# A change to a kernel

A Trainium2 kernel in Tile. Each change is traced through the code before it is run; then its result is given, and at the end why.

## The inputs

The reference program's inputs, by name, type and shape:

~~~text
x: float32 [1, 256, 64, 64]
L0_conv_Wq: float32 [256, 256]
L0_conv_Wk: float32 [256, 256]
L0_conv_Wv: float32 [256, 256]
L0_conv_Wout: float32 [256, 768]
L0_conv_bout: float32 [256]
L1_conv_w_in: float32 [256, 256]
L1_conv_b_in: float32 [256]
L1_conv_dw_w: float32 [256, 1, 3, 3]
L1_conv_dw_b: float32 [256]
L1_conv_ln_g: float32 [256]
L1_conv_ln_b: float32 [256]
L1_conv_w_off: float32 [256, 144]
L1_conv_b_off: float32 [144]
L1_conv_w_mask: float32 [256, 72]
L1_conv_b_mask: float32 [72]
L1_conv_w_out: float32 [256, 256]
L1_conv_b_out: float32 [256]
L1_conv_bn_g: float32 [256]
L1_conv_bn_b: float32 [256]
L1_conv_bn_mean: float32 [256]
L1_conv_bn_var: float32 [256]
L2_attn_wq_w: float32 [256, 256]
L2_attn_wq_b: float32 [256]
L2_attn_wk_w: float32 [256, 256]
L2_attn_wk_b: float32 [256]
L2_attn_wv_w: float32 [256, 256]
L2_attn_wv_b: float32 [256]
L2_attn_wo_w: float32 [256, 256]
L2_attn_wo_b: float32 [256]
L2_attn_wg_w: float32 [1, 1024]
L2_attn_wg_b: float32 [1]
L2_attn_kv_norm_scale: float32 [1, 8, 1, 32, 32]
L2_attn_qk_norm_scale: float32 [1, 8, 1]
L2_ffn_router_w: float32 [8, 256]
L2_ffn_w1: float32 [8, 256, 256]
L2_ffn_b1: float32 [8, 256]
L2_ffn_w2: float32 [8, 256, 256]
L2_ffn_b2: float32 [8, 256]
L3_attn_Wq: float32 [256, 256]
L3_attn_bq: float32 [256]
L3_attn_Wk: float32 [256, 256]
L3_attn_bk: float32 [256]
L3_attn_Wv: float32 [256, 256]
L3_attn_bv: float32 [256]
L3_ffn_Wg: float32 [256, 8]
L3_ffn_bg: float32 [8]
L3_ffn_W1: float32 [8, 256, 1024]
L3_ffn_b1: float32 [8, 1024]
L3_ffn_W2: float32 [8, 1024, 256]
L3_ffn_b2: float32 [8, 256]
~~~

## The kernel

This version passes the check below. Parts that the changes do not touch are left out, as marked.

~~~python
from contextlib import ExitStack
import numpy as np
import concourse.bass as bass
import concourse.tile as tile
from concourse import mybir
from concourse.masks import make_identity
F32 = mybir.dt.float32
BF16 = mybir.dt.bfloat16
I32 = mybir.dt.int32
AF = mybir.ActivationFunctionType
ALU = mybir.AluOpType
AX = mybir.AxisListType
PSUM = bass.MemoryType.PSUM
DRAM = bass.MemoryType.DRAM
P = 128
C = 256
HW = 64
N = HW * HW
NT = N // P
NB = 512
NBLK = N // NB
TPB = NB // P
NH = 8
D = C // NH
NE = 8
PT = 9
GP = NH * PT
PADW = HW + 2
# ... lines 29 to 34 stand in the diff
for _name, _n in [
    ("bout0", 2), ("dw_w", 18), ("dw_b", 2), ("ln_g", 2), ("ln_b", 2), ("b_out", 2), ("bn_g", 2), ("bn_b", 2), ("bn_mean", 2),
    ("bn_var", 2), ("f2_b1", 2 * NE), ("bq3", 2), ("bk3", 2), ("f3_b1", 8 * NE),
]:
    PP[_name] = slice(_at, _at + _n)
    _at += _n
NPP = _at
PR = {}
_at = 0
# ... lines 44 to 46 left out
]:
    PR[_name] = slice(_at, _at + _n)
    _at += _n
NPR = _at
def bc(ap, axis, n):
    ap = ap.unsqueeze(axis)
    shape = list(ap.shape)
    shape[axis] = n
    return ap.to_broadcast(shape)
class Net:
    def __init__(self, tc, A):
        self.tc, self.nc, self.A = tc, tc.nc, A
        self.w = {}
    def constants(self, pool):
        nc = self.nc
        self.ident = pool.tile([P, P], F32, tag="ident", name="ident")
        make_identity(nc, self.ident)
        self.ones_row = pool.tile([1, P], F32, tag="ones_row", name="ones_row")
        nc.gpsimd.memset(self.ones_row, 1.0)
# ... lines 66 to 71 stand in the diff
                                channel_multiplier=1, compare_op=ALU.is_ge, fill=0.0)
        nc.gpsimd.affine_select(out=self.grp, in_=self.grp, pattern=[[8, 16], [0, 8]], base=7,
                                channel_multiplier=-1, compare_op=ALU.is_ge, fill=0.0)
        self.pp = pool.tile([P, NPP], F32, tag="pp", name="pp")
        nc.sync.dma_start(out=self.pp, in_=self.A["pp"])
    def weights(self, pool, names):
        for i, name in enumerate(names):
            src = self.A[name].rearrange("(k p) n -> p k n", p=P)
            w = pool.tile(list(src.shape), F32, tag=name, name=name)
            eng = self.nc.sync if i % 2 == 0 else self.nc.scalar
            eng.dma_start(out=w, in_=src)
            self.w[name] = w
    def late_weights(self, pool):
        self.pr = pool.tile([P, NPR], F32, tag="pr", name="pr")
        self.nc.scalar.dma_start(out=self.pr, in_=self.A["pr"].partition_broadcast(P))
    def par(self, name, i=0, n=1):
        at = PP[name].start + i
        return self.pp[:, at : at + n]
    def row(self, name):
        return self.pr[:, PR[name]]
    def mm(self, out, pairs):
        for i, (lhsT, rhs) in enumerate(pairs):
            self.nc.tensor.matmul(out, lhsT, rhs, start=(i == 0), stop=(i == len(pairs) - 1))
    def rstd(self, pool, var, eps, tag):
        nc = self.nc
        r = pool.tile(list(var.shape), F32, tag=tag, name=tag)
        nc.vector.tensor_scalar_add(r, var, eps)
        nc.scalar.activation(r, r, AF.Sqrt)
        nc.vector.reciprocal(r, r)
# ... lines 101 to 113 stand in the diff
            mean = pool.tile([P, 2], F32, tag="mean", name="gn_mean")
            nc.vector.tensor_copy(mean, mean_ps)
            dev = pool.tile([P, 2], F32, tag="dev", name="gn_dev")
            nc.vector.tensor_sub(dev, mv[:, :, 0], mean)
            nc.vector.tensor_mul(dev, dev, dev)
# ... lines 119 to 128 stand in the diff
        st = pool.tile([P, n, 6], F32, tag="ln_st", name="ln_st")
        mv = pool.tile([P, n, 2], F32, tag="ln_mv", name="ln_mv")
        for i in range(n):
            nc.vector.bn_stats(st[:, i, :], x[:, i, :])
            nc.vector.bn_aggr(mv[:, i, :], st[:, i, :])
        r = self.rstd(pool, mv[:, :, 1], eps, "ln_rstd")
        for i in range(n):
            nc.vector.tensor_scalar(out[:, i, :], x[:, i, :], mv[:, i, 0:1], r[:, i : i + 1], ALU.subtract, ALU.mult)
    def to_channels(self, ps_pool, tag, src, dst):
        nc = self.nc
        for k in range(2):
            ps = ps_pool.tile([P, NB], F32, tag=tag, name="tr_ps")
            for i in range(TPB):
                nc.tensor.transpose(ps[:, i * P : (i + 1) * P], src[:, i, k * P : (k + 1) * P], self.ident)
            if k == 0:
# ... lines 144 to 259 stand in the diff
        nc.vector.tensor_mul(bn_s, bn_s, self.par("bn_g", 0, 2))
        bn_t = pool.tile([P, 2], F32, tag="bn_t", name="bn_t")
        nc.vector.tensor_sub(bn_t, self.par("b_out", 0, 2), self.par("bn_mean", 0, 2))
# ... lines 263 to 269 stand in the diff
            with tc.tile_pool(name="l1", bufs=1) as pool:
                y = pool.tile([P, 2, 2, HROWS, PADW], F32, tag="y", name="l1_y")
                nc.gpsimd.memset(y[:, :, 0, 0, :], 0.0)
# ... lines 273 to 282 stand in the diff
                    tc.tile_pool(name="l1w", bufs=2) as wp,
                    tc.tile_pool(name="l1_ps", bufs=1, space=PSUM) as ps,
                ):
                    self.layer1_near(y, t, xd, far, vpool, dpool, wp, ps)
            with tc.If(nc.values_load(far[0:1, 0:1]) > 0), tc.tile_pool(name="l1x", bufs=1) as pool:
                xc = pool.tile([P, 2, N], F32, tag="x", name="l1_x")
                nc.sync.dma_start(out=xc, in_=xd.rearrange("m p n -> p m n"))
                self.layer1_any(xc, t)
    def layer1_near(self, y, t, xd, far, pool, dpool, wp, ps):
# ... lines 292 to 296 left out
        for at in (0, VW - 2):
            edge = vt[at : at + 2].rearrange("a b c -> (a b c)").rearrange("(p k) -> p k", p=P)
            nc.scalar.dma_start(out=edge, in_=zero[:, : edge.shape[1]])
            nc.scalar.dma_start(out=vt[2 : HW + 2, at : at + 2, :].rearrange("a b c -> a (b c)"), in_=zero[:HW, :])
        for b in range(NBLK):
            vs = wp.tile([P, TPB, C], F32, tag="vs", name="l1_v", bufs=1)
            for i in range(0, TPB, 2):
                p = ps.tile([P, 2, C], F32, tag="f", name="l1_v_ps", bufs=2)
                for j in range(2):
                    r = b * TPB + i + j
                    for kt in range(2):
                        for h in range(2):
                            nc.tensor.matmul(p[h * HW : (h + 1) * HW, j, :], y[:, kt, h, r + 1, 1 : HW + 1],
                                             w["w_in1"][:, kt, :], start=(kt == 0), stop=(kt == 1))
                nc.vector.tensor_add(vs[:, i : i + 2, :], p, bc(self.row("b_in"), 1, 2))
            for h in range(2):
                r0 = HH * h + b * TPB + 2
                nc.sync.dma_start(out=vt[2 : HW + 2, r0 : r0 + TPB, :], in_=vs[h * HW : (h + 1) * HW])
# ... lines 315 to 333 left out
    def near_block(self, b, xd, t, y, vks, chunk, spare, bn_s, bn_t, wp, ps):
        nc, w = self.nc, self.w
        R = TPB
        f = [ps.tile([P, 2, C], F32, tag="f", name="l1_f_ps", bufs=2) for i in range(2)]
        for m in range(2):
            for tap in range(PT):
                ky, kx = tap // 3, tap % 3
                s = wp.tile([P, R, 2, HW], F32, tag="tap", name="l1_tap", bufs=3)
                src = y[:, m, :, R * b + ky : R * b + ky + R, kx : kx + HW].rearrange("p h r x -> p r h x")
# ... lines 343 to 350 left out
        st = wp.tile([P, R, 6], F32, tag="st", name="l1_st")
        mv = wp.tile([P, R, 2], F32, tag="mv", name="l1_mv")
# ... lines 353 to 395 left out
        for kx in range(3):
            ks = slice(kx * K3, (kx + 1) * K3)
            tmp = wp.tile([P, R, 2, 3, K3], F32, tag="tmp", name="l1_tmp", bufs=1) if kx else None
# ... lines 399 to 401 left out
            if kx:
                part = tx[:, :, kx : kx + 2].rearrange("p r d e q -> p r (d e q)")
# ... lines 404 to 406 left out
        for dy in range(5):
            ts = [term(dy - ky, ky) for ky in range(3) if 0 <= dy - ky < 3]
# ... lines 409 to 417 left out
        for i in range(2):
# ... lines 419 to 421 left out
            acc = ps.tile([P, 2, 2, P], F32, tag="acc", name="l1_acc_ps", bufs=2)
            for j in range(2):
                r = 2 * i + j
                for dy in range(5):
                    at = r + dy
                    vk = vks[2 * b + at // 2][:, :, at % 2, :].rearrange("p d (g c) -> p d g c", c=D)
                    pr = wp.tile([P, 5, NH, D], F32, tag="pr", name="l1_pr", bufs=3)
# ... lines 429 to 440 left out
            for m in range(2):
# ... lines 442 to 445 left out
                xs = sx[:, m, :, 2 * i : 2 * i + 2].rearrange("p h r x -> p r h x")
# ... lines 447 to 471 left out
                inside = tpool.tile([1, PADW + 1, PADW], F32, tag="inside", name="inside", bufs=1)
# ... lines 473 to 479 left out
                        ps = ps_t.tile([P, 2, C], F32, tag="ps", name="pt_ps")
# ... lines 481 to 495 left out
        with tc.tile_pool(name="l1a_tok", bufs=4, space=PSUM) as ps:
# ... lines 497 to 510 left out
        base = pool.tile([P, 2, T4, GP], F32, tag="base", name="base")
        nc.vector.tensor_copy(base, base_i.rearrange("p c t g q -> p c t (g q)"))
        g_i = pool.tile([P, NH, PT], I32, tag="g_i", name="g_i")
        nc.gpsimd.iota(g_i, pattern=[[1, NH], [0, PT]], base=0, channel_multiplier=0)
# ... lines 515 to 542 left out
                pos = wp.tile([P, 2, T4, GP], F32, tag="pos", name="pos")
# ... lines 544 to 557 left out
                at = wp.tile([P, T4, GP], F32, tag="at", name="at")
# ... lines 559 to 579 left out
                acc = wp.tile([P, T4, C], F32, tag="acc", name="acc", bufs=2)
# ... lines 581 to 615 left out
            self.tc.tile_pool(name="st", bufs=3) as pool,
# ... lines 617 to 624 left out
        with tc.tile_pool(name="a2", bufs=1) as pool:
            ctxt = pool.tile([P, NT, C], F32, tag="ctxt", name="ctxt")
            sim = pool.tile([P, NT, NH], F32, tag="sim", name="sim")
            gate = pool.tile([P, NT, NH], F32, tag="gate", name="gate")
# ... lines 629 to 689 left out
                tmp = wp.tile([P, TPB, 2 * C], F32, tag="tmp", name="a2_tmp", bufs=1)
# ... lines 691 to 695 left out
                sq = wp.tile([P, TPB, 2 * C], F32, tag="tmp", name="a2_sq", bufs=1)
                nc.scalar.activation(sq, kv, AF.Square)
                ss = wp.tile([P, TPB, 2 * NH], F32, tag="ss", name="a2_ss")
# ... lines 699 to 721 left out
                    before = wp.tile([P, 2, P], F32, tag="before", name="a2_before")
# ... lines 723 to 762 left out
            one = pool.tile([NH, 1], F32, tag="one", name="a2s_one")
# ... lines 764 to 787 left out
    def top2(self, pool, lg):
        nc = self.nc
        S = [P, NT, NE]
        it_i = pool.tile([P, NE], I32, tag="it_i", name="it_i")
        nc.gpsimd.iota(it_i, pattern=[[1, NE]], base=0, channel_multiplier=0)
# ... lines 793 to 795 left out
        for r in range(2):
            m = pool.tile([P, NT], F32, tag=f"m{r}", name=f"top_m{r}")
            nc.vector.tensor_reduce(m, lg, AX.X, ALU.max)
            key = pool.tile(S, F32, tag="key", name="top_key")
# ... lines 800 to 822 left out
    def moe(self, t, L, hidden, residual):
# ... lines 824 to 827 left out
        with (
            tc.tile_pool(name=f"f{L}", bufs=1) as pool,
            tc.tile_pool(name=f"f{L}e", bufs=2) as ep,
        ):
# ... lines 832 to 835 left out
            with (
                tc.tile_pool(name=f"f{L}n", bufs=2) as wp,
                tc.tile_pool(name=f"f{L}n_ps", bufs=2, space=PSUM) as ps,
            ):
                for b in range(NBLK):
                    tiles = slice(b * TPB, (b + 1) * TPB)
# ... lines 842 to 847 left out
                    for i in range(TPB):
                        at = slice((b * TPB + i) * P, (b * TPB + i + 1) * P)
# ... lines 850 to 855 left out
            with (
                tc.tile_pool(name=f"f{L}h", bufs=2) as hp,
                tc.tile_pool(name=f"f{L}_ps1", bufs=3, space=PSUM) as ps1,
                tc.tile_pool(name=f"f{L}_ps2", bufs=3, space=PSUM) as ps2,
# ... lines 860 to 884 left out
    def attn3(self, t):
        nc, tc, w = self.nc, self.tc, self.w
        wq = w["w_qkv3"]
        with tc.tile_pool(name="a3", bufs=1) as pool:
# ... lines 889 to 891 left out
            with (
                tc.tile_pool(name="a3n", bufs=2) as wp,
                tc.tile_pool(name="a3n_ps", bufs=2, space=PSUM) as ps,
            ):
                for b in range(NBLK):
                    cols = slice(b * NB, (b + 1) * NB)
# ... lines 898 to 909 left out
            with (
                tc.tile_pool(name="a3w", bufs=2) as wp,
                tc.tile_pool(name="a3_pss", bufs=3, space=PSUM) as ps_s,
                tc.tile_pool(name="a3_pst", bufs=2, space=PSUM) as ps_t,
                tc.tile_pool(name="a3_pso", bufs=2, space=PSUM) as ps_o,
            ):
                for b in range(NBLK):
                    qT = wp.tile([P, 2, NB], F32, tag="qT", name="a3_qT")
                    for m in range(2):
                        p = ps_s.tile([P, NB], F32, tag="s", name="a3_q_ps")
                        self.mm(p, [(wq[:, kt, m * P : (m + 1) * P], nT[:, kt, b * NB : (b + 1) * NB]) for kt in range(2)])
                        nc.scalar.activation(qT[:, m, :], p, AF.Identity, bias=self.par("bq3", m))
                    for i in range(TPB):
                        ti = b * TPB + i
                        s = wp.tile([P, N], F32, tag="s", name="a3_s")
                        mx = wp.tile([P, NBLK], F32, tag="mx", name="a3_mx")
                        for j in range(NBLK):
                            cols = slice(j * NB, (j + 1) * NB)
                            p = ps_s.tile([P, NB], F32, tag="s", name="a3_s_ps")
                            self.mm(p, [(qT[:, m, i * P : (i + 1) * P], kT[:, m, cols]) for m in range(2)])
                            nc.vector.tensor_reduce(mx[:, j : j + 1], p, AX.X, ALU.max)
                            nc.scalar.copy(s[:, cols], p)
                        top = wp.tile([P, 1], F32, tag="top", name="a3_top")
                        nc.vector.tensor_reduce(top, mx, AX.X, ALU.max)
                        nc.vector.tensor_scalar_mul(top, top, -1.0 / 16.0)
                        tot = wp.tile([P, 1], F32, tag="tot", name="a3_tot")
                        nc.scalar.activation(s, s, AF.Exp, bias=top, scale=1.0 / 16.0, accum_out=tot)
                        nc.vector.reciprocal(tot, tot)
                        o = ps_o.tile([P, C], F32, tag="o", name="a3_o_ps")
                        for j in range(NBLK):
                            p = ps_t.tile([P, NB], F32, tag="t", name="a3_t_ps")
                            for kk in range(TPB):
                                at = j * NB + kk * P
                                nc.tensor.transpose(p[:, kk * P : (kk + 1) * P], s[:, at : at + P], self.ident)
                            sT = wp.tile([P, NB], F32, tag="sT", name="a3_sT", bufs=3)
                            nc.vector.tensor_copy(sT, p)
                            for kk in range(TPB):
                                nc.tensor.matmul(o, sT[:, kk * P : (kk + 1) * P], v[:, j * TPB + kk, :],
                                                 start=(j == 0 and kk == 0), stop=(j == NBLK - 1 and kk == TPB - 1))
                        nc.vector.scalar_tensor_tensor(t[:, ti, :], o, tot, t[:, ti, :], ALU.mult, ALU.add)
    def run(self, x, out):
        tc, nc = self.tc, self.nc
        with tc.tile_pool(name="const", bufs=1) as cpool, ExitStack() as left:
            image = ExitStack()
            ipool = image.enter_context(tc.tile_pool(name="img", bufs=1, side="right"))
            xc = ipool.tile([P, 2, N], F32, tag="xc", name="xc")
# ... lines 956 to 975 stand in the diff
            self.attn3(t)
            self.moe(t, 3, 1024, False)
            self.store(t, out)
def lay_out(i):
    i = {k: np.asarray(v) for k, v in i.items()}
    cat = np.concatenate
    cols = lambda a: a.reshape(-1, P).T
    w_om = cat([i["L1_conv_w_off"], i["L1_conv_w_mask"]], 1)
    b_om = cat([i["L1_conv_b_off"], i["L1_conv_b_mask"]])
# ... lines 985 to 991 stand in the diff
        "w_om1p": w_om[:, by_point],
        "w_out1": i["L1_conv_w_out"],
        "w_qkv2": cat([i["L2_attn_wq_w"].T, i["L2_attn_wk_w"].T, i["L2_attn_wv_w"].T], 1),
        "w_o2": i["L2_attn_wo_w"].T,
        "w_r2": i["L2_ffn_router_w"].T,
        "w_qkv3": cat([i["L3_attn_Wq"], i["L3_attn_Wk"], i["L3_attn_Wv"]], 1),
        "w_g3": i["L3_ffn_Wg"],
        "kvn_ed": i["L2_attn_kv_norm_scale"].reshape(NH, D, D).transpose(0, 2, 1).reshape(-1),
        "kvn_de": i["L2_attn_kv_norm_scale"].reshape(NH * D, D),
# ... lines 1001 to 1009 left out
    pp = {
        "bout0": cols(i["L0_conv_bout"]), "dw_w": dw, "dw_b": cols(i["L1_conv_dw_b"]),
        "ln_g": cols(i["L1_conv_ln_g"]), "ln_b": cols(i["L1_conv_ln_b"]), "b_out": cols(i["L1_conv_b_out"]),
        "bn_g": cols(i["L1_conv_bn_g"]), "bn_b": cols(i["L1_conv_bn_b"]),
        "bn_mean": cols(i["L1_conv_bn_mean"]), "bn_var": cols(i["L1_conv_bn_var"]),
        "f2_b1": cols(i["L2_ffn_b1"]), "bq3": cols(i["L3_attn_bq"]), "bk3": cols(i["L3_attn_bk"]),
        "f3_b1": cols(i["L3_ffn_b1"]),
    }
    a["pp"] = cat([pp[k] for k in PP], 1)
    pr = {
        "ln_g": i["L1_conv_ln_g"], "ln_b": i["L1_conv_ln_b"],
        "b_om": b_om, "b_omp": b_om[by_point],
        "b_qkv2": cat([i["L2_attn_wq_b"], i["L2_attn_wk_b"], i["L2_attn_wv_b"]]),
# ... lines 1023 to 1025 left out
    a["pr"] = cat([pr[k] for k in PR])
    return {k: np.ascontiguousarray(v) for k, v in a.items()}
def kernel(**inputs):
# ... lines 1029 to 1033 left out
    A = {}
    feed = {}
    for name, a in arrays.items():
        A[name] = nc.dram_tensor(f"in_{name}", a.shape, mybir.dt.from_np(a.dtype), kind="ExternalInput").ap()
# ... lines 1038 to 1043 left out
~~~

## The check

Each version is built for the chip and then run in the instruction-level simulator with its race detector on. The run must end, and the outputs must be finite and agree with the reference within bounds. A version can fail by a data race, a semaphore race, a deadlock, NaN or inf, wrong values, a read of memory that it has not written, or a refusal by the build. The simulator fills memory that was never written with NaN and refuses most reads of bytes that still belong to an earlier tile. Tile gives a tile its slot at its first write; tiles of one tag take their slots in the order in which the code first writes them, while other ready work may be reordered; a deadlock over slots is found when the kernel is built.

## Change 1, to the kernel above

~~~diff
--- before.py
+++ after.py
@@ -29,6 +29,10 @@
 HH = HW // 2
 HROWS = HH + 2
 VW = HW + 4
+WINS = (64, 32, 16)
+TR, TCOL = 8, 16
+WROWS = {64: 4, 32: 2, 16: 1}
+WCOLS = {64: 2, 32: 1, 16: 1}
 NPOS = 34 * P
 PP = {}
 _at = 0
@@ -66,6 +70,7 @@
         self.one = pool.tile([P, 1], F32, tag="one", name="one")
         nc.gpsimd.memset(self.one, 1.0)
         self.ones_col = self.one
+        self.mom = pool.tile([P, 2, 2], F32, tag="mom", name="mom")
         self.grp = pool.tile([P, 16, 8], F32, tag="grp", name="grp")
         nc.gpsimd.memset(self.grp, 0.125)
         nc.gpsimd.affine_select(out=self.grp, in_=self.grp, pattern=[[-8, 16], [0, 8]], base=0,
@@ -101,13 +106,20 @@
         return r
     def group_norm(self, x, dst):
         nc, tc = self.nc, self.tc
-        with tc.tile_pool(name="gn", bufs=1) as pool, tc.tile_pool(name="gn_ps", bufs=1, space=PSUM) as ps:
+        with tc.tile_pool(name="gn", bufs=1) as pool:
             mv = pool.tile([P, 2, 2], F32, tag="mv", name="gn_mv")
             for m in range(2):
                 st = pool.tile([P, NBLK, 6], F32, tag=f"st{m}", name="gn_st")
                 for j in range(NBLK):
                     nc.vector.bn_stats(st[:, j, :], x[:, m, j * NB : (j + 1) * NB])
                 nc.vector.bn_aggr(mv[:, m, :], st)
+            mean, r = self.group_scale(pool, mv)
+            for m in range(2):
+                for out, src in dst(m):
+                    nc.vector.tensor_scalar(out, src, mean[:, m : m + 1], r[:, m : m + 1], ALU.subtract, ALU.mult)
+    def group_scale(self, pool, mv):
+        nc, tc = self.nc, self.tc
+        with tc.tile_pool(name="gn_ps", bufs=1, space=PSUM) as ps:
             grp = self.grp.rearrange("p a b -> p (a b)")
             mean_ps = ps.tile([P, 2], F32, tag="mean", name="gn_mean_ps")
             self.mm(mean_ps, [(grp, mv[:, :, 0])])
@@ -119,10 +131,7 @@
             nc.vector.tensor_add(dev, dev, mv[:, :, 1])
             var_ps = ps.tile([P, 2], F32, tag="var", name="gn_var_ps")
             self.mm(var_ps, [(grp, dev)])
-            r = self.rstd(pool, var_ps, 1e-5, "gn_rstd")
-            for m in range(2):
-                for out, src in dst(m):
-                    nc.vector.tensor_scalar(out, src, mean[:, m : m + 1], r[:, m : m + 1], ALU.subtract, ALU.mult)
+            return mean, self.rstd(pool, var_ps, 1e-5, "gn_rstd")
     def layer_norm(self, pool, x, out, eps):
         nc = self.nc
         n = x.shape[1]
@@ -144,116 +153,343 @@
                 nc.scalar.copy(dst[:, k, :], ps)
             else:
                 nc.vector.tensor_copy(dst[:, k, :], ps)
-    def layer0(self, xc):
-        nc, tc, w = self.nc, self.tc, self.w
-        wins = []
-        with (
-            tc.tile_pool(name="l0", bufs=1) as pool,
-            tc.tile_pool(name="l0s", bufs=2) as spool,
-        ):
-            self.weights(pool, ["w_qkv0", "w_out0"])
-            y = pool.tile([P, 2, N], F32, tag="y", name="l0_y")
-            self.group_norm(xc, lambda m: [(y[:, m, :], xc[:, m, :])])
-            for ws in (64, 32, 16):
-                left = ws // 2
-                lo = left - ws - 6
-                nd = ws + 14
-                m = pool.tile([P, nd, HW], BF16, tag=f"mask{ws}", name=f"mask{ws}")
-                nc.gpsimd.memset(m, 1.0)
-                for a in range(2):
-                    part = m[a * HW : (a + 1) * HW]
-                    for pat, base, cm in (
-                        ([[1, nd], [0, HW]], lo - a - (left - ws + 1), 0),
-                        ([[-1, nd], [0, HW]], left - lo + a, 0),
-                        ([[0, nd], [-1, HW]], left, 1),
-                        ([[0, nd], [1, HW]], ws - 1 - left, -1),
-                    ):
-                        nc.gpsimd.affine_select(out=part, in_=part, pattern=pat, base=base, channel_multiplier=cm,
-                                                compare_op=ALU.is_ge, fill=0.0)
-                wins.append((ws, left, lo, m))
-            for hf in range(2):
-                q = pool.tile([P, N], F32, tag="q", name=f"l0_q{hf}")
-                k = pool.tile([P, N], F32, tag="k", name=f"l0_k{hf}")
-                v = pool.tile([P, NT, 2, 96], F32, tag="v", name=f"l0_v{hf}")
-                with tc.tile_pool(name="l0_psa", bufs=3, space=PSUM) as ps_a:
-                    for dst, base in ((q, 0), (k, C)):
-                        for nb in range(NBLK):
-                            ps = ps_a.tile([P, NB], F32, tag="ps", name="l0_qk_ps")
-                            cols = slice(base + hf * P, base + hf * P + P)
-                            self.mm(ps, [(w["w_qkv0"][:, kt, cols], y[:, kt, nb * NB : (nb + 1) * NB]) for kt in range(2)])
-                            nc.scalar.activation(dst[:, nb * NB : (nb + 1) * NB], ps, AF.Sigmoid)
-                    nc.gpsimd.memset(v[:, :, :, 32:64], 1.0)
-                    ss = spool.tile([P, NT, 4], F32, tag="ss", name="l0_ss", bufs=1)
-                    for nb in range(NBLK):
-                        ps = ps_a.tile([P, TPB, 2, 2, D], F32, tag="ps", name="l0_v_ps")
-                        cols = slice(2 * C + hf * P, 2 * C + hf * P + P)
-                        for i in range(TPB):
-                            t = nb * TPB + i
-                            self.mm(ps[:, i].rearrange("p a b c -> p (a b c)"),
-                                    [(y[:, kt, t * P : (t + 1) * P], w["w_qkv0"][:, kt, cols]) for kt in range(2)])
-                        sq = spool.tile([P, TPB, 4, D], F32, tag="sq", name="l0_sq", bufs=1)
-                        nc.scalar.activation(sq, ps.rearrange("p t a b c -> p t (a b) c"), AF.Square)
-                        nc.vector.tensor_reduce(ss[:, nb * TPB : (nb + 1) * TPB, :], sq, AX.X, ALU.add)
-                        for j in range(2):
-                            nc.vector.tensor_copy(v[:, nb * TPB : (nb + 1) * TPB, :, 64 * j : 64 * j + 32], ps[:, :, :, j, :])
-                    nc.vector.tensor_scalar_max(ss, ss, 1e-24)
-                    nc.scalar.activation(ss, ss, AF.Sqrt)
-                    nc.vector.reciprocal(ss, ss)
-                    for j in range(2):
-                        vj = v[:, :, :, 64 * j : 64 * j + 32]
-                        nc.vector.tensor_mul(vj, vj, bc(ss.rearrange("p t (a b) -> p t a b", b=2)[:, :, :, j], 3, D))
+    def consts0(self, pool):
+        nc = self.nc
+        self.head_at = pool.tile([P, NBLK, 4 * NBLK], F32, tag="head_at", name="head_at")
+        nc.gpsimd.memset(self.head_at, 0.0)
+        for h in range(4):
+            flat = self.head_at[h * D : (h + 1) * D].rearrange("p a b -> p (a b)")
+            nc.gpsimd.memset(flat[:, h : h + 36 * (NBLK - 1) + 1 : 36], 1.0)
+        self.gate = pool.tile([P, TR, HW], F32, tag="gate", name="gate")
+        nc.gpsimd.memset(self.gate, 1.0)
+        nc.gpsimd.memset(self.gate[:, :, 0:1], 0.0)
+    def masks0(self, pool, tmp):
+        nc = self.nc
+        it_i = tmp.tile([P, 1], I32, tag="it_i", name="m_it")
+        nc.gpsimd.iota(it_i, pattern=[[0, 1]], base=0, channel_multiplier=1)
+        pos = {}
+        for nm, n, op, arg in (("r", TR, ALU.logical_shift_right, 4), ("c", TCOL, ALU.bitwise_and, 15)):
+            k_i = tmp.tile([P, 1], I32, tag=f"k{nm}_i", name="m_ki")
+            nc.vector.tensor_single_scalar(k_i, it_i, arg, op)
+            kf = tmp.tile([P, 1], F32, tag=f"k{nm}", name="m_k")
+            nc.vector.tensor_copy(kf, k_i)
+            q_i = tmp.tile([P, n], I32, tag=f"q{nm}_i", name="m_qi")
+            nc.gpsimd.iota(q_i, pattern=[[1, n]], base=0, channel_multiplier=0)
+            d = tmp.tile([P, n], F32, tag=f"d{nm}", name="m_d")
+            nc.vector.tensor_copy(d, q_i)
+            nc.vector.tensor_scalar(d, d, -1.0, kf[:, 0:1], ALU.mult, ALU.add)
+            pos[nm] = d
+        def inside(out, d, at, ws):
+            lo, hi = float(-(ws // 2) - at), float(ws // 2 - 1 - at)
+            nc.vector.tensor_single_scalar(out, d, lo, ALU.is_ge)
+            nc.vector.scalar_tensor_tensor(out, d, hi, out, ALU.is_le, ALU.mult)
+        M = {}
+        for ws in WINS:
+            nr, ncol = WROWS[ws], WCOLS[ws]
+            rows = tmp.tile([P, 3, TR], F32, tag="rows", name="m_rows")
+            cols = tmp.tile([P, 2 * ncol + 1, TCOL], F32, tag="cols", name="m_cols")
+            for i, di in enumerate((-nr, 0, nr)):
+                inside(rows[:, i], pos["r"], TR * di, ws)
+            for j in range(2 * ncol + 1):
+                inside(cols[:, j], pos["c"], TCOL * (ncol - j), ws)
+            full = pool.tile([P, 3, 2 * ncol + 1, TR, TCOL], BF16, tag=f"mask{ws}", name=f"mask{ws}")
+            for i in range(3):
+                nc.gpsimd.tensor_tensor(full[:, i], bc(bc(rows[:, i], 1, 2 * ncol + 1), 3, TCOL), bc(cols, 2, TR), ALU.mult)
+            M[ws] = full.rearrange("p i j r c -> p i j (r c)")
+        return M
+    def layer0(self, xc, x, xd, done):
+        nc, tc = self.nc, self.tc
+        mom = self.mom
+        with tc.tile_pool(name="l0", bufs=1) as pool:
+            q = [pool.tile([P, N], F32, tag=f"q{hf}", name=f"l0_q{hf}") for hf in range(2)]
+            k = [pool.tile([P, N], F32, tag=f"k{hf}", name=f"l0_k{hf}") for hf in range(2)]
+            v = [pool.tile([P, NT, P], F32, tag=f"v{hf}", name=f"l0_v{hf}") for hf in range(2)]
+            S = [pool.tile([P, NT, D], F32, tag=f"S{hf}", name=f"l0_S{hf}") for hf in range(2)]
+            rec = [pool.tile([3 * D, NB], F32, tag=f"rec{hf}", name=f"l0_rec{hf}") for hf in range(2)]
+            sel = pool.tile([3 * D, NBLK, 4, D], F32, tag="sel", name="l0_sel")
+            for wi in range(3):
+                qs = slice(wi * D, (wi + 1) * D)
+                nc.gpsimd.tensor_copy(sel[qs], bc(self.ident[qs, qs].rearrange("p (a b) -> p a b", b=4), 3, D))
+            with tc.tile_pool(name="l0m", bufs=1) as tmp:
+                M = self.masks0(pool, tmp)
+            self.consts0(pool)
+            with tc.tile_pool(name="l0y", bufs=1) as ypool:
+                y = ypool.tile([P, 2, N], F32, tag="y", name="l0_y")
+                tiled = lambda a: a.rearrange("p (i j r c) -> p i r j c", i=NBLK, j=4, r=TR)
+                raster = lambda a: a.rearrange("p (i r j c) -> p i r j c", i=NBLK, r=TR, j=4)
+                self.group_norm(xc, lambda m: [(tiled(y[:, m])[:, i], raster(xc[:, m])[:, i]) for i in range(NBLK)])
+                done()
                 with (
-                    tc.tile_pool(name="l0_pss", bufs=2, space=PSUM) as ps_s,
-                    tc.tile_pool(name="l0_psv", bufs=1, space=PSUM) as ps_v,
+                    tc.tile_pool(name="l0g", bufs=1) as gpool,
+                    tc.tile_pool(name="l0a", bufs=2) as wp,
+                    tc.tile_pool(name="l0a_ps", bufs=2, space=PSUM) as ps,
                 ):
-                    for qb in range(NBLK):
-                        self.window_block(hf, qb, q, k, v, wins, xc, spool, ps_s, ps_v)
-    def window_block(self, hf, qb, q, k, v, wins, xc, spool, ps_s, ps_v):
+                    self.weights(ypool, ["w_qk0", "w_kv0"])
+                    for hf in range(2):
+                        self.project0(hf, y, q[hf], k[hf], v[hf], S[hf], wp, ps)
+                        self.norms0(q[hf], k[hf], rec[hf], gpool, wp, ps)
+            with (
+                tc.tile_pool(name="l0o", bufs=1) as wop,
+                tc.tile_pool(name="l0w", bufs=2) as wp,
+                tc.tile_pool(name="l0_ps", bufs=1, space=PSUM) as ps,
+            ):
+                self.weights(wop, ["w_out0"])
+                self.load0 = [0.0, 0.0]
+                bd = [[wp.tile([P, 4, P], F32, tag=f"bd{wi}{i}", name=f"l0_bd{wi}", bufs=1) for i in range(2)] for wi in range(2)]
+                for b in bd[0] + bd[1]:
+                    nc.gpsimd.memset(b, 0.0)
+                st = [pool.tile([P, NBLK, 6], F32, tag=f"st{m}", name="l0_st") for m in range(2)]
+                self.later = []
+                for hf in range(2):
+                    self.half0(hf, q[hf], k[hf], v[hf], S[hf], rec[hf], sel, M, bd, x, xd, st, wp, ps)
+                while self.later:
+                    self.later.pop(0)()
+                for m in range(2):
+                    nc.vector.bn_aggr(mom[:, m, :], st[m])
+    def project0(self, hf, y, q, k, v, S, wp, ps):
         nc, w = self.nc, self.w
-        y0 = qb * 8
-        spans = []
-        for ws, left, lo, m in wins:
-            ts = [t for t in range(NT) if lo <= y0 - 2 * t <= left]
-            spans.append((ts[0], ts[-1]))
-        o = spool.tile([P, 3, NB], F32, tag="o", name="l0_o")
-        nrm = spool.tile([P, 3, NB], F32, tag="nrm", name="l0_nrm", bufs=1)
-        for pair in range(2):
-            av = ps_v.tile([P, 3, NB], F32, tag="av", name="l0_av")
-            for t in range(spans[0][0], spans[0][1] + 1):
-                s = ps_s.tile([P, 2, NB], F32, tag="s", name="l0_s")
+        for dst, base in ((q, 0), (k, C)):
+            cols = slice(base + hf * P, base + hf * P + P)
+            for nb in range(NBLK):
+                p = ps.tile([P, NB], F32, tag="qk", name="l0_qk_ps")
+                self.mm(p, [(w["w_qk0"][:, kt, cols], y[:, kt, nb * NB : (nb + 1) * NB]) for kt in range(2)])
+                nc.scalar.activation(dst[:, nb * NB : (nb + 1) * NB], p, AF.Sigmoid)
+        cols = slice(hf * 2 * P, (hf + 1) * 2 * P)
+        for nb in range(NBLK):
+            ts = slice(nb * TPB, (nb + 1) * TPB)
+            kt4 = wp.tile([P, TPB, P], F32, tag="kt", name="l0_kt")
+            ss = wp.tile([P, TPB, 4], F32, tag="ss", name="l0_ss")
+            vs = v[:, ts, :].rearrange("p t (h c) -> p t h c", c=D)
+            for i in range(0, TPB, 2):
+                p = ps.tile([P, 2, 2, P], F32, tag="kv", name="l0_kv_ps")
+                for j in range(2):
+                    t = nb * TPB + i + j
+                    self.mm(p[:, j].rearrange("p a c -> p (a c)"),
+                            [(y[:, kt, t * P : (t + 1) * P], w["w_kv0"][:, kt, cols]) for kt in range(2)])
+                nc.scalar.activation(kt4[:, i : i + 2, :], p[:, :, 0, :], AF.Sigmoid)
+                nc.vector.tensor_copy(v[:, nb * TPB + i : nb * TPB + i + 2, :], p[:, :, 1, :])
+            sq = wp.tile([P, TPB, 4, D], F32, tag="sq", name="l0_sq", bufs=1)
+            nc.gpsimd.tensor_tensor(sq, vs, vs, ALU.mult)
+            nc.vector.tensor_reduce(ss, sq, AX.X, ALU.add)
+            nc.vector.tensor_scalar_max(ss, ss, 1e-24)
+            nc.scalar.activation(ss, ss, AF.Sqrt)
+            nc.vector.reciprocal(ss, ss)
+            nc.vector.tensor_mul(vs, vs, bc(ss, 3, D))
+            p = ps.tile([P, TPB, P], F32, tag="S", name="l0_S_ps", bufs=1)
+            for i in range(TPB):
+                self.mm(p[:, i, :], [(kt4[:, i, :], v[:, nb * TPB + i, :])])
+            for h in range(4):
+                hp = slice(h * D, (h + 1) * D)
+                (nc.scalar.copy if h % 2 else nc.vector.tensor_copy)(S[hp, ts, :], p[hp, :, hp])
+    def norms0(self, q, k, rec, ypool, wp, ps):
+        nc = self.nc
+        G = ypool.tile([P, NBLK, 4, TR, TCOL], F32, tag="G", name="l0_G")
+        k5 = k.rearrange("p (i j r c) -> p i j r c", i=NBLK, j=4, r=TR)
+        nc.gpsimd.memset(G[:, :, :, 0, :], 0.0)
+        for r in range(1, TR):
+            (nc.vector, nc.gpsimd)[r % 2].tensor_tensor(G[:, :, :, r, :], G[:, :, :, r - 1, :], k5[:, :, :, r - 1, :], ALU.add)
+        tot = ypool.tile([P, NBLK, 4, TCOL], F32, tag="tot", name="l0_tot")
+        nc.vector.tensor_tensor(tot, G[:, :, :, TR - 1, :], k5[:, :, :, TR - 1, :], ALU.add)
+        for i in range(1, NBLK):
+            if i > 1:
+                nc.vector.tensor_tensor(tot[:, i - 1], tot[:, i - 1], tot[:, i - 2], ALU.add)
+            g = G[:, i]
+            (nc.vector, nc.gpsimd)[i % 2].tensor_tensor(g, g, bc(tot[:, i - 1], 2, TR), ALU.add)
+        nc.vector.tensor_tensor(tot[:, NBLK - 1], tot[:, NBLK - 1], tot[:, NBLK - 2], ALU.add)
+        p = ps.tile([P, NB], F32, tag="nrm", name="l0_nrm_ps", bufs=1)
+        for i in range(NBLK):
+            for wi, ws in enumerate(WINS):
+                half, ni = ws // 2, ws // 2 // TR
+                d1 = wp.tile([P, TR, HW], F32, tag="d1", name="l0_d1")
+                out = d1.rearrange("p r (j c) -> p j r c", j=4)
+                hi = G[:, i + ni] if i + ni < NBLK else bc(tot[:, NBLK - 1], 2, TR)
+                if i >= ni:
+                    for j in range(4):
+                        nc.gpsimd.tensor_tensor(out[:, j], hi[:, j], G[:, i - ni, j], ALU.subtract)
+                else:
+                    for j in range(4):
+                        nc.scalar.copy(out[:, j], hi[:, j])
+                e = wp.tile([P, TR, HW], F32, tag="e", name="l0_e")
+                flat = lambda a: a.rearrange("p r x -> p (r x)")
+                nc.vector.tensor_tensor_scan(flat(e), flat(self.gate), flat(d1), 0.0, ALU.mult, ALU.add)
+                d2 = wp.tile([P, TR, HW], F32, tag="d2", name="l0_d2")
+                a, b = half + 1, HW - half + 1
+                nc.scalar.copy(d2[:, :, :a], e[:, :, half - 1 : half - 1 + a])
+                if b > a:
+                    nc.gpsimd.tensor_tensor(d2[:, :, a:b], e[:, :, a + half - 1 : b + half - 1], e[:, :, a - half - 1 : b - half - 1], ALU.subtract)
+                b = max(a, b)
+                nc.vector.tensor_tensor(d2[:, :, b:], bc(e[:, :, HW - 1], 2, HW - b), e[:, :, b - half - 1 : HW - half - 1], ALU.subtract)
+                pr = wp.tile([P, 4, TR, TCOL], F32, tag="prq", name="l0_prq")
+                nc.vector.tensor_tensor(pr, d2.rearrange("p r (j c) -> p j r c", j=4),
+                                        q[:, i * NB : (i + 1) * NB].rearrange("p (j r c) -> p j r c", j=4, r=TR), ALU.mult)
+                nc.tensor.matmul(p[wi * D : (wi + 1) * D, :], self.head_at[:, i, :], pr.rearrange("p j r c -> p (j r c)"),
+                                 start=(i == 0), stop=(i == NBLK - 1))
+        nc.vector.tensor_scalar_add(rec, p[: 3 * D], 1e-6)
+        nc.vector.reciprocal(rec, rec)
+    def half0(self, hf, q, k, v, S, rec, sel, M, bd, x, xd, st, wp, ps):
+        nc, w = self.nc, self.w
+        I8 = lambda a: a.rearrange("p (i j) e -> p i j e", j=4)
+        F32_ = wp.tile([P, NT, D], F32, tag="F32", name="l0_F32", bufs=1)
+        F64_ = wp.tile([P, NT, D], F32, tag="F64", name="l0_F64", bufs=1)
+        R = wp.tile([P, NT, D], F32, tag="R", name="l0_R", bufs=1)
+        f32, f64, r, s4 = I8(F32_), I8(F64_), I8(R), I8(S)
+        add = lambda o, a: nc.gpsimd.tensor_tensor(o, o, a, ALU.add)
+        nc.gpsimd.tensor_copy(F32_, S)
+        add(f32[:, 1:], s4[:, :-1])
+        add(f32[:, :-1], s4[:, 1:])
+        nc.gpsimd.tensor_copy(R, F32_)
+        for d in (2, 3):
+            add(r[:, d:], s4[:, :-d])
+            add(r[:, :-d], s4[:, d:])
+        nc.gpsimd.tensor_copy(F64_, R)
+        add(f64[:, :, 1:], r[:, :, :-1])
+        add(f64[:, :, :-1], r[:, :, 1:])
+        def states(wi, fsum, i, tiles):
+            b = bd[wi][i % 2]
+            for h in range(4):
+                hp = slice(h * D, (h + 1) * D)
+                nc.gpsimd.tensor_copy(b[hp, :, hp], fsum[hp, tiles, :])
+            return b
+        q4 = q.rearrange("p (i j n) -> p i j n", i=NBLK, j=4)
+        for ih in range(2):
+            rows = slice(4 * ih, 4 * ih + 4)
+            o64 = wp.tile([P, 4, NB], F32, tag="o64", name="l0_o64", bufs=1)
+            for J in range(4):
+                Jk = J + 2 if J < 2 else J - 2
+                b = states(0, F64_, J, slice(16 * ih + J, 16 * ih + 16, 4))
+                jobs = []
+                for Ik in range(NBLK):
+                    i0, i1 = max(4 * ih, Ik - 3), min(4 * ih + 3, Ik + 3)
+                    if i0 > i1:
+                        continue
+                    n = i1 - i0 + 1
+                    mask = bc(M[64][:, 1, J - Jk + 2, :], 1, n)
+                    jobs.append((4 * Ik + Jk, q4[:, i0 : i1 + 1, J, :], n, [("a", slice(0, n), i0 - 4 * ih, 1, mask)]))
+                accs = self.region0({"a": [(b[:, i, :], q4[:, 4 * ih + i, J, :], i) for i in range(4)]}, jobs, k, v, wp, ps)
+                nc.scalar.copy(o64[:, :, J * P : (J + 1) * P], accs["a"].rearrange("p (i n) -> p i n", i=4))
+            for I in range(4 * ih, 4 * ih + 4):
+                jobs = []
+                di = 4 if I < 4 else -4
+                for Jk in range(4):
+                    j0, j1 = max(0, Jk - 2), min(3, Jk + 2)
+                    n = j1 - j0 + 1
+                    mask = M[64][:, 1 + di // 4, j0 - Jk + 2 : j1 - Jk + 3, :]
+                    jobs.append((4 * (I + di) + Jk, q4[:, I, j0 : j1 + 1, :], n, [("a", slice(0, n), j0, 1, mask)]))
+                self.out_rows(hf, I, self.region0({"a": []}, jobs, k, v, wp, ps), o64[:, I - 4 * ih, :], rec, sel, x, xd, st, wp, ps, 0)
+                b = states(1, F32_, I, slice(4 * I, 4 * I + 4))
+                jobs = []
+                for di in (-2, 2, -1, 0, 1):
+                    if not 0 <= I + di < NBLK:
+                        continue
+                    for Jk in range(4):
+                        j0, j1 = max(0, Jk - 1), min(3, Jk + 1)
+                        n = j1 - j0 + 1
+                        e0, e1 = j0 - Jk + 1, j1 - Jk + 2
+                        if abs(di) == 2:
+                            outs = [("b", slice(0, n), j0, 1, M[32][:, 1 + di // 2, e0:e1, :])]
+                        else:
+                            side = slice(0, 3, 2) if n == 3 else (slice(1, 2) if Jk == 0 else slice(0, 1))
+                            es = slice(0, 3, 2) if n == 3 else (slice(2, 3) if Jk == 0 else slice(0, 1))
+                            outs = [("b", side, j0 + side.start, 2, M[32][:, 1, es, :]),
+                                    ("c", slice(0, n), j0, 1, M[16][:, 1 + di, e0:e1, :])]
+                        jobs.append((4 * (I + di) + Jk, q4[:, I, j0 : j1 + 1, :], n, outs))
+                accs = self.region0({"b": [(b[:, j, :], q4[:, I, j, :], j) for j in range(4)], "c": []}, jobs, k, v, wp, ps)
+                self.out_rows(hf, I, accs, None, rec, sel, x, xd, st, wp, ps, 1)
+    def region0(self, full, jobs, k, v, wp, ps):
+        nc = self.nc
+        accs, left, opened = {}, {}, {}
+        for nm, fs in full.items():
+            accs[nm] = ps.tile([P, NB], F32, tag=nm, name=f"l0_{nm}_ps")
+            left[nm] = sum(o[0] == nm for job in jobs for o in job[3])
+            opened[nm] = bool(fs)
+        def body(i):
+            key, qs, n, outs = jobs[i]
+            sms = []
+            for pair in range(2):
+                s = ps.tile([P, 2, n, P], F32, tag="s", name="l0_s", bufs=2)
                 for j in range(2):
                     hp = slice((2 * pair + j) * D, (2 * pair + j + 1) * D)
-                    nc.tensor.matmul(s[:, j, :], k[hp, t * P : (t + 1) * P], q[hp, qb * NB : (qb + 1) * NB],
-                                     start=True, stop=True)
-                prev = s
-                for wi, (ws, left, lo, m) in enumerate(wins):
-                    if not spans[wi][0] <= t <= spans[wi][1]:
+                    nc.tensor.matmul(s[:, j], k[hp, key * P : (key + 1) * P], qs[hp], start=True, stop=True)
+                ns = [len(range(*o[1].indices(n))) for o in outs]
+                dve = sum(0.06 + 0.29 * t for t in ns)
+                pool = sum(0.07 + 0.53 * t for t in ns)
+                src, eng = s, nc.vector
+                if self.load0[1] + pool < self.load0[0] + dve:
+                    self.load0[1] += pool
+                    src = wp.tile([P, 2, n, P], F32, tag="sc", name="l0_sc")
+                    nc.scalar.copy(src, s)
+                    eng = nc.gpsimd
+                else:
+                    self.load0[0] += dve
+                for o, t in zip(outs, ns):
+                    sm = wp.tile([P, 2, t, P], F32, tag="sm", name="l0_sm", bufs=5)
+                    eng.tensor_tensor(sm, src[:, :, o[1], :], bc(o[4], 1, 2), ALU.mult)
+                    sms.append((pair, o, t, sm))
+            return sms
+        def tail(i, sms):
+            key = jobs[i][0]
+            for o in jobs[i][3]:
+                nm, _, at, step, _ = o
+                left[nm] -= 1
+                for pair, oo, t, sm in sms:
+                    if oo is not o:
                         continue
-                    d0 = y0 - 2 * t - lo
-                    sm = spool.tile([P, 2, NB], F32, tag=f"sm{wi}", name=f"l0_sm{wi}")
-                    mask = bc(m[:, d0 : d0 + 8, :].rearrange("p a b -> p (a b)"), 1, 2)
-                    eng = nc.gpsimd if wi == 2 else nc.vector
-                    eng.tensor_tensor(sm, prev if wi == 2 else s, mask, ALU.mult)
-                    prev = sm
                     for j in range(2):
-                        nc.tensor.matmul(av[64 * j : 64 * j + 64, wi, :], v[:, t, pair, 32 * j : 32 * j + 64], sm[:, j, :],
-                                         start=(t == spans[wi][0]), stop=(t == spans[wi][1]))
-            h0, h1 = 2 * pair * D, (2 * pair + 1) * D
-            nc.scalar.copy(o[h0 : h0 + D], av[0:32])
-            nc.scalar.copy(nrm[h0 : h0 + D], av[32:64])
-            nc.scalar.copy(nrm[h1 : h1 + D], av[64:96])
-            nc.scalar.copy(o[h1 : h1 + D], av[96:128])
-        nc.vector.tensor_scalar_add(nrm, nrm, 1e-6)
-        nc.vector.reciprocal(nrm, nrm)
-        nc.vector.tensor_mul(o, o, nrm)
-        for m in range(2):
-            ps = ps_v.tile([P, NB], F32, tag="out", name="l0_out_ps")
-            self.mm(ps, [(w["w_out0"][:, wi * 2 + hf, m * P : (m + 1) * P], o[:, wi, :]) for wi in range(3)])
-            xs = xc[:, m, qb * NB : (qb + 1) * NB]
-            if hf == 0:
-                nc.vector.scalar_tensor_tensor(xs, ps, self.par("bout0", m), xs, ALU.add, ALU.add)
-            else:
-                nc.vector.tensor_add(xs, xs, ps)
+                        hp = slice((2 * pair + j) * D, (2 * pair + j + 1) * D)
+                        out = accs[nm].rearrange("p (t n) -> p t n", n=P)[hp, at : at + step * (t - 1) + 1 : step, :]
+                        nc.tensor.matmul(out, v[:, key, hp], sm[:, j], start=not opened[nm], stop=(left[nm] == 0))
+                opened[nm] = True
+        prev = None
+        for nm, fs in full.items():
+            for n, (b, qs, at) in enumerate(fs):
+                nc.tensor.matmul(accs[nm][:, at * P : (at + 1) * P], b, qs, start=(n == 0), stop=False)
+        for i in range(len(jobs)):
+            sms = body(i)
+            if self.later:
+                self.later.pop(0)()
+            if prev is not None:
+                tail(i - 1, prev)
+            prev = sms
+        tail(len(jobs) - 1, prev)
+        return accs
+    def out_rows(self, hf, I, accs, o64, rec, sel, x, xd, st, wp, ps, part):
+        nc, w = self.nc, self.w
+        if part == 0:
+            self.o0 = wp.tile([P, 3, NB], F32, tag="o", name="l0_o")
+            nc.vector.tensor_add(self.o0[:, 0, :], accs["a"], o64)
+        o = self.o0
+        def scale(wi, acc):
+            def go():
+                p = ps.tile([P, NB], F32, tag="x", name="l0_x_ps")
+                ws = slice(wi * D, (wi + 1) * D)
+                self.mm(p, [(sel[ws, I].rearrange("p h f -> p (h f)"), rec[ws, :])])
+                nc.vector.tensor_mul(o[:, wi, :], o[:, wi, :], p)
+            return go
+        if part == 0:
+            self.later.append(scale(0, None))
+            return
+        nc.scalar.copy(o[:, 1, :], accs["b"])
+        nc.scalar.copy(o[:, 2, :], accs["c"])
+        xs = wp.tile([P, 2, NB], F32, tag="xs", name="l0_xs", bufs=1)
+        cols = slice(I * NB, (I + 1) * NB)
+        src = x.rearrange("(m p) n -> p m n", p=P) if hf == 0 else xd.rearrange("m p n -> p m n")
+        nc.sync.dma_start(out=xs, in_=src[:, :, cols])
+        if hf == 0:
+            for m in range(2):
+                nc.gpsimd.tensor_scalar(xs[:, m, :], xs[:, m, :], self.par("bout0", m), None, ALU.add)
+        def project(m):
+            def go():
+                p = ps.tile([P, NB], F32, tag="x", name="l0_x_ps")
+                self.mm(p, [(w["w_out0"][:, wi * 2 + hf, m * P : (m + 1) * P], o[:, wi, :]) for wi in range(3)])
+                pv = p.rearrange("p (j r c) -> p j r c", j=4, r=TR)
+                xv = xs[:, m, :].rearrange("p (r j c) -> p j r c", r=TR, j=4)
+                nc.vector.tensor_add(xv, xv, pv)
+                if hf == 1:
+                    nc.vector.bn_stats(st[m][:, I, :], xs[:, m, :])
+                if m == 1:
+                    nc.sync.dma_start(out=xd.rearrange("m p n -> p m n")[:, :, cols], in_=xs)
+            return go
+        self.later += [scale(1, None), scale(2, None), project(0), project(1)]
     def bn(self, pool):
         nc = self.nc
         bn_s = self.rstd(pool, self.par("bn_var", 0, 2), 1e-5, "bn_s")
@@ -263,7 +499,7 @@
         nc.vector.tensor_mul(bn_t, bn_t, bn_s)
         nc.vector.tensor_add(bn_t, bn_t, self.par("bn_b", 0, 2))
         return bn_s, bn_t
-    def layer1(self, t, xd, take):
+    def layer1(self, t, xd):
         nc, tc = self.nc, self.tc
         with tc.tile_pool(name="l1f", bufs=1) as fpool:
             far = fpool.tile([1, 1], I32, tag="far", name="far")
@@ -273,10 +509,21 @@
                 nc.gpsimd.memset(y[:, :, 1, HROWS - 1, :], 0.0)
                 for side in (0, PADW - 1):
                     nc.gpsimd.memset(y[:, :, :, :, side : side + 1], 0.0)
-                take(lambda xc, m: [
-                    (y[:, m, 0, 1:HROWS, 1 : HW + 1], xc[:, m, : (HH + 1) * HW].rearrange("p (a b) -> p a b", b=HW)),
-                    (y[:, m, 1, 0 : HROWS - 1, 1 : HW + 1], xc[:, m, (HH - 1) * HW :].rearrange("p (a b) -> p a b", b=HW)),
-                ])
+                with tc.tile_pool(name="l1g", bufs=3) as gpool:
+                    mean, r = self.group_scale(gpool, self.mom)
+                    for i in range(NBLK):
+                        xs = gpool.tile([P, 2, TR, HW], F32, tag="xs", name="l1_xs")
+                        (nc.sync, nc.scalar)[i % 2].dma_start(
+                            out=xs.rearrange("p m a b -> p m (a b)"), in_=xd.rearrange("m p n -> p m n")[:, :, i * NB : (i + 1) * NB])
+                        for h in range(2):
+                            lo, hi = max(TR * i, 0 if h == 0 else HH - 1), min(TR * i + TR, HH + 1 if h == 0 else HW)
+                            if lo >= hi:
+                                continue
+                            at = lo + 1 - h * HH
+                            for m in range(2):
+                                nc.vector.tensor_scalar(
+                                    y[:, m, h, at : at + hi - lo, 1 : HW + 1], xs[:, m, lo - TR * i : hi - TR * i, :],
+                                    mean[:, m : m + 1], r[:, m : m + 1], ALU.subtract, ALU.mult)
                 with (
                     tc.tile_pool(name="l1v", bufs=1) as vpool,
                     tc.tile_pool(name="l1d", bufs=1, space=DRAM) as dpool,
@@ -956,20 +1203,15 @@
             for m in range(2):
                 (nc.sync, nc.scalar)[m].dma_start(out=xc[:, m, :], in_=x[m * P : (m + 1) * P, :])
             self.constants(cpool)
-            self.layer0(xc)
             dpool = left.enter_context(tc.tile_pool(name="imgd", bufs=1, space=DRAM))
             xd = dpool.tile([2, P, N], F32, tag="xd", name="xd")
-            for m in range(2):
-                (nc.sync, nc.scalar)[m].dma_start(out=xd[m], in_=xc[:, m, :])
+            self.layer0(xc, x, xd, image.close)
             self.late_weights(left.enter_context(tc.tile_pool(name="weights", bufs=1)))
             tpool = left.enter_context(tc.tile_pool(name="tok", bufs=1))
             t = tpool.tile([P, NT, C], F32, tag="t", name="t")
-            def take(dst):
-                self.group_norm(xc, lambda m: dst(xc, m))
-                image.close()
             with tc.tile_pool(name="weights1", bufs=1) as wpool:
                 self.weights(wpool, ["w_in1", "w_om1p", "w_out1"])
-                self.layer1(t, xd, take)
+                self.layer1(t, xd)
             self.weights(left.enter_context(tc.tile_pool(name="weights2", bufs=1)), ["w_qkv2", "w_o2", "w_r2", "w_qkv3", "w_g3"])
             self.attn2(t)
             self.moe(t, 2, 256, True)
@@ -985,7 +1227,8 @@
     at = np.arange(2 * GP).reshape(NH, PT, 2).transpose(2, 1, 0).reshape(-1)
     by_point = cat([at, 2 * GP + np.arange(GP).reshape(NH, PT).T.reshape(-1)])
     a = {
-        "w_qkv0": cat([i["L0_conv_Wq"].T, i["L0_conv_Wk"].T, i["L0_conv_Wv"].T], 1),
+        "w_qk0": cat([i["L0_conv_Wq"].T, i["L0_conv_Wk"].T], 1),
+        "w_kv0": cat([i["L0_conv_W" + a][h * P : (h + 1) * P].T for h in range(2) for a in "kv"], 1),
         "w_out0": i["L0_conv_Wout"].T,
         "w_in1": i["L1_conv_w_in"],
         "w_om1": w_om,
~~~

### Trace

1. The hunks in order.
- Constants `WINS, TR, TCOL, WROWS, WCOLS`; a tile `mom` [P,2,2] in const.
- `group_norm` split; `group_scale` owns the two PSUM tiles.
- Layer 0 rewritten: `consts0`, `masks0`, `project0`, `norms0`, `half0`, `region0`, `out_rows`. SBUF pools l0, l0m, l0y, l0g, l0a, l0o, l0w; PSUM pools l0a_ps (qk, kv, S, nrm) and l0_ps (a, b, c, s, x).
- `layer1` reloads `xd` in eight blocks and normalises from `mom`.
- `run` passes `x`, `xd` and `image.close` to layer 0; `lay_out` replaces `w_qkv0` with `w_qk0`, `w_kv0`.

2. Does `group_scale` return something dead? `mean` and the rstd tile come from the caller's pool; `var_ps` is read inside rstd before the PSUM pool closes. `mom` is written by `bn_aggr(mom[:, m, :], st[m])` for both m, after `later` is drained. It closes.

3. SBUF in the projection phase, in bytes. l0: q, k, v 98304; S 8192; rec 4096; sel 4096; masks 3840+2304+2304; head_at 1024; gate 2048; st 384: 126592. l0y: 32768+8192. l0g: 16384+2048. l0a: kt, d1, e, d2, prq at 4096 each, sq 2048, ss 128: 22656. Sum 208640. Const: 512+512+4+16+512+480, about 2036, giving 210676 against about 212992. `xc` is closed by `done()` before l0g. The margin is thin, but it fits. Half phase: 126592+6144+73728+2036 = 208500, which also fits.

4. PSUM banks. l0a_ps: qk 2, kv 2, S 1, nrm 1, six in all. l0_ps: a, b, c, x one each; `s` is [P,2,n,P] with n up to 4, 4096 bytes, two banks, two buffers: four. Total eight, exactly full.

5. Masks. d = key - query inside a tile; `at` = TR*di for rows and TCOL*(ncol-j) for columns. Use: `j0 - Jk + 2` for ws 64 means j = jq-Jk+2, so Jk-jq = ncol-j. Rows: index 1+di//4 gives di = ±4. They agree.

6. Norm sums. `head_at` flat index 36i+h is row i, column 4i+h. half=32: a=33, `e[31:64]` has 33 entries; the tail has 31 and reads `e[0:31]`. half=8: a=9, b=57, middle `e[16:64]` minus `e[0:48]`, tail `e[48:55]`, seven. G[:, :, :, 0] is memset, and `tot` is fully written. Three nrm groups share a bank at partitions 0, 32, 64: separate quadrants, which the Trainium skill's PSUM page calls independent. It closes.

7. Accumulation flags in `region0`. With a full list, only n==0 has start, covering 128 partitions; later column slices find clear bits and overwrite. With an empty list, the first job's four matmuls each start in their own quadrant before `opened[nm] = True`. Later jobs add or overwrite by column. This stands.

8. Can `sm` with bufs=5 deadlock? Body i with two outputs writes four sm, and body i+1 four more before tail i is written. The sixth sm write waits for slot 0, freed by tail i's matmuls. Those need only the first four sm, already written, and the accumulators; none needs the sixth. They are ready work and may run ahead. `s` readers likewise precede its reuse. No cycle appears.

9. The `later` queue. Part 1 appends four closures; within one `ih`, the next I's part-0 region has four jobs, popping all four. Then scale(0) is popped in the first job of part 1. `xs` (bufs=1) is therefore done before its next load, and `o` (bufs=2) is not outrun. At a change of ih or hf, the J regions pop the rest. It closes.

10. Engines. GpSimd reads `src = wp.tile(... "sc")`, copied from PSUM by ScalarE, so it never reads PSUM. The direct branch uses VectorE with one PSUM input. Legal.

11. Where do the score matmuls land? `s = ps.tile([P, 2, n, P], F32, tag="s", ...)` and `nc.tensor.matmul(s[:, j], ...)`. Each j takes n*512 bytes, with j=1 starting at n*512.
- n=4 (ih=0, J=0, Ik=0: i0=0, i1=3): j=1 covers 2048..4095, the second bank alone.
- n=2 (Ik=5: i0=2): j=1 covers 1024..2047, inside the first.
- n=1 (Ik=6: i0=3): 512..1023.
- n=3 (Ik=4: i0=1, i1=3): j=1 covers 1536..3071.

Does n=3 cross a bank? A bank ends at 2048 and the slot is bank aligned, so columns 0..127 of this output lie in bank 0 and 128..383 in bank 1. Yes, in one instruction.

12. Could another line keep n=3 out? Ik=4 with ih=0 gives n=3 in the first region, J=0. The row regions give n=3 for Jk=0 (j 0..2, ws 64) and for Jk=1,2 with ±1. The tile shape follows n, not 4; sharing the tag enlarges the slot and leaves the strides unchanged. Nothing pads j to a bank.

13. The Trainium skill's PSUM page states that a single matmul instruction can only target one bank on this chip, with 512 fp32 as the limit. Here 384 columns are within the count, but the placement straddles two banks. It also says that start clears only the bank holding the output's start address, so bank 1's bits would be stale even if such an output ran.

14. Layer 1 reload: i=3, h=0: lo=24, hi=32, at=25; i=4, h=0: lo=32, hi=33, at=33; h=1 at i=3: lo=31, at=0; i=7: lo=56, hi=64, at=25. The rows not filled here, y half 0 row 0 and half 1 row 33, are memset. Loads of `xd` follow layer 0's stores, which Tile tracks. It closes.

15. Weighing. Arithmetic, flags, slots and space hold. The one certain fault is the n=3 score matmul across two banks, reached on every schedule and fixed at trace time by its shape. The likely first outcome is a refusal by the build; if the check looked only at column counts, wrong accumulation bits could show later instead.

Verdict before the run: the build refuses it (chance of passing: 27 in 100).

### Result

The version failed with a data race.

~~~text
PsumBankConflict: PSUM bank conflict (core 0): PE WRITE(l0_s_1727) and the earlier PE WRITE(l0_s_1727) both use PSUM bank 1, partitions 0-31, and nothing orders them: the earlier instruction is PE instruction #340 and engine PE is only synchronized with PE instructions through #329. PSUM collision: two Tensor Engine matmuls from different row tiles (stationary operands at SBUF partitions 0 and 32, tiling mode 32x128) write the same PSUM bank quadrant (partitions 0-127 and 0-127) without ordering. The PE array runs different row tiles of one tiling mode concurrently; on trn2 this is NRT error 1004 (PSUM_COLLISION) at 4 or more fp32 columns per matmul and silently wrong sums at 1-2 columns.
Prior Instruction I-1728 :  PE Matmult wait:S[DVE_49]>=397 out=[dt.float32@l0_s_1727_set:[[768, 128], [1, 384]]] in=[dt.float32@l0_q0_86_set+512:[[4096, 32], [512, 3], [1, 128]], dt.float32@l0_k0_88_set+2304:[[4096, 32], [1, 128]]] start_tensor_calc=True stop_tensor_calc=True tile_size=(32, 128) tile_position=(0, 0) 
Current Instruction I-1729 :  PE Matmult out=[dt.float32@l0_s_1727_set+384:[[768, 128], [1, 384]]] in=[dt.float32@l0_q0_86_set+131584:[[4096, 32], [512, 3], [1, 128]], dt.float32@l0_k0_88_set+133376:[[4096, 32], [1, 128]]] start_tensor_calc=True stop_tensor_calc=True tile_size=(32, 128) tile_position=(32, 0)  update:S[PE_49]+=5
~~~

## Trying a fix

The message names two score matmuls into one `l0_s` tile: instructions I-1728 and I-1729, stationary operands at SBUF partitions 0 and 32, both in tiling mode 32x128. The pitch 768 is 2*3*128, so n is 3; j=0 writes fp32 columns 0..383 and j=1 starts at +384. A bank holds 512 columns, so j=1 shares the first bank with j=0 in columns 384..511 and straddles into the next. Nothing orders these two different row tiles on that bank. The line at fault is `s = ps.tile([P, 2, n, P], ...)`: its j stride is n*128. Only n=4 separates the banks; n=1 and n=2 would also collide, without straddling. Each j needs its own bank. Fixing the stride at 512 inside the tile does this for both pairs and every job.

~~~diff
--- before.py
+++ after.py
@@ -407,5 +407,5 @@
             sms = []
             for pair in range(2):
-                s = ps.tile([P, 2, n, P], F32, tag="s", name="l0_s", bufs=2)
+                s = ps.tile([P, 2, 4, P], F32, tag="s", name="l0_s", bufs=2)[:, :, :n]
                 for j in range(2):
                     hp = slice((2 * pair + j) * D, (2 * pair + j + 1) * D)
~~~

With a j stride of 512 columns, `s[:, 0]` and `s[:, 1]` start in separate banks and neither straddles. The slot already had 4096 bytes for n=4, so the total stays at eight banks. Slicing to n keeps both readers off unwritten columns. Reuse of a slot follows its reader. The tail matmuls contract over all 128 partitions, and each `x` write waits for the previous read. The remaining risk is an arithmetic or ordering fault later in the rewritten layer. Chance of passing: 80 in 100.

The patched version stopped with an error in the simulator.

~~~text
RuntimeError: I-2175: start=False matmul into l0_a_ps_2136 accumulates into some of its elements and overwrites others (their has_written bits differ): an earlier matmul of the group wrote a different footprint
~~~

### A second try, on top of the first

The first message is gone; another fault that the collision hid now shows. The message names a start=False matmul into `l0_a_ps` whose elements differ in has_written. Regions with a non-empty list for `a` first write all four column slices. The row region passes `{"a": []}`: its first job has Jk=0, so j runs 0..2 and its four start=True matmuls write columns 0..383. Job Jk=1 has j 0..3 and writes columns 0..511, adding to 384 and overwriting 128 in one matmul. Accumulator `c` has the same slip: Jk=0 writes tiles 0..1, then Jk=1 writes 0..2. Step 7 accepted this mixture as adding or overwriting by column. Starting with a job that covers four tiles would mend `a`, but no job of `c` covers four tiles. A zero matmul over the whole bank, issued first for each empty list, gives every later matmul uniform bits.

~~~diff
--- before.py
+++ after.py
@@ -235,4 +235,6 @@
             ):
                 self.weights(wop, ["w_out0"])
+                self.blank = wop.tile([P, P], F32, tag="blank", name="l0_blank")
+                nc.gpsimd.memset(self.blank, 0.0)
                 self.load0 = [0.0, 0.0]
                 bd = [[wp.tile([P, 4, P], F32, tag=f"bd{wi}{i}", name=f"l0_bd{wi}", bufs=1) for i in range(2)] for wi in range(2)]
@@ -402,5 +404,5 @@
             accs[nm] = ps.tile([P, NB], F32, tag=nm, name=f"l0_{nm}_ps")
             left[nm] = sum(o[0] == nm for job in jobs for o in job[3])
-            opened[nm] = bool(fs)
+            opened[nm] = True
         def body(i):
             key, qs, n, outs = jobs[i]
@@ -442,4 +444,6 @@
         prev = None
         for nm, fs in full.items():
+            if not fs:
+                nc.tensor.matmul(accs[nm], self.blank, k[:, :NB], start=True, stop=False)
             for n, (b, qs, at) in enumerate(fs):
                 nc.tensor.matmul(accs[nm][:, at * P : (at + 1) * P], b, qs, start=(n == 0), stop=False)
~~~

The opener writes 512 columns on all 128 partitions with exact zeros, since `k` holds finite sigmoids. Every tail matmul of `a`, `b` and `c` then only adds, and the values are unchanged. `blank` adds 512 bytes in the half phase: about 209012 against about 212,800. No PSUM is added. The main risk is a third fault later, in the stores and reloads of `xd` or in the numbers. Chance of passing: 83 in 100.

The patched version passed the check.

The collision did not return, and the run ended with outputs within bounds; the patched version was not run on a chip. The stride cures the race. The opener meets the simulator's rule of uniform bits: it leaves the values as they were and costs one extra matmul for each empty list, 32 in all. The opener was not tested without the stride, nor was `c` shown alone to fail.

## Why change 1 failed

Two rules decide. The Trainium skill's PSUM page: different row tiles may not access one bank at the same time, and software must order them. The page reports error 1004 measured for such writes at 4 or more columns. The old `[P, 2, NB]` tile gave each head a bank.

The simulator also refuses a start=False matmul, issued as in this kernel, whose elements carry mixed bits. By the page a chip adds or overwrites element by element, so that mixture is a fault only under the check's rule, not a wrong sum on the chip. Each old `av` matmul wrote all 512 columns of its group.

The trace in hindsight. Step 11 missed the fault, though its byte ranges are right. It put n=2 at "1024..2047, inside the first" and n=1 at "512..1023" without asking which row tile each head's matmul uses. A bank has to do more than contain each output.

Step 13 cited the one-bank limit, and step 15 forecast a refusal by the build from it. The program got past the build. Step 15's "one certain fault" is false as well: the row-tile collision, which it does not list, was just as fixed by the tile shapes and is the fault reported. The straddle is still at odds with the skill page; its effect is not shown by the runs, and the patched version does not have it.

Step 7's "Later jobs add or overwrite by column" matches the page's account of the chip, but it did not ask whether one matmul does both. The second run refused that, so step 15's "flags ... hold" is false under this check.

Step 12's list is short: ws 64 with Jk=3, and Ik=3 with ih=1 in the J regions, also give n=3; in the ws 32 and 16 region every di does with Jk=1 and 2. The byte sums of step 3 and the bank count of step 4 recount correctly.

To carry over. When a PSUM tile holding outputs of matmuls from different row groups gets a variable inner size, compute each output's bank for every size. Unordered row tiles of one tiling mode that write the same quadrant need separate banks even where their bytes are disjoint. Then list the columns each accumulating matmul writes: under this check, one issued as in this kernel that meets both set and clear bits is refused.
